# Relative-position cross-attention followed by a shared and routed expert feed-forward

A Trainium2 kernel in raw Bass, and a series of changes to it. Each change is traced through the code, then its result is given.

The kernel normalizes and projects 8192 tokens in 16 groups of 512, attends in four quads of four heads with a relative-position term, and keeps the residual stream in `acc`. It then runs a shared gated feed-forward over the groups and a routed one over 39 sorted tiles of 256 rows, the routed part standing between the two halves of the shared part. Each up product uses high and low parts of both operands: the scalar engine makes the high part of the routed weights and rows, the vector engine subtracts to get the low part, and the tensor engine sums three matmuls per bank. For each chunk the gate product goes to PSUM bank `c % 2` and the up product to bank `2 + c % 2`; the scalar engine applies Gelu and the vector engine multiplies. The engines run separate instruction streams over buffers of two or four slots, and counting semaphores order them.

## The inputs

The reference program's inputs, by name, type and shape:

~~~text
x: float32 [128, 64, 128]
ctx_1024: float32 [128, 64, 128]
L0_xattn_wq: float32 [128, 128]
L0_xattn_bq: float32 [128]
L0_xattn_wk: float32 [128, 128]
L0_xattn_bk: float32 [128]
L0_xattn_wv: float32 [128, 128]
L0_xattn_bv: float32 [128]
L0_xattn_wo: float32 [128, 128]
L0_xattn_bo: float32 [128]
L0_xattn_rel_emb: float32 [129, 8]
L0_ffn_w1s: float32 [128, 512]
L0_ffn_w2s: float32 [128, 512]
L0_ffn_w3s: float32 [512, 128]
L0_ffn_W1: float32 [8, 128, 512]
L0_ffn_W2: float32 [8, 128, 512]
L0_ffn_W3: float32 [8, 512, 128]
L0_ffn_Wg: float32 [128, 8]
~~~

## The kernel

This version passes the check below. Parts that the changes do not touch are left out, as marked.

~~~python
from contextlib import ExitStack
import concourse.bass as bass
from concourse import mybir
P = 128
F32 = mybir.dt.float32
F32R = mybir.dt.float32r
I32 = mybir.dt.int32
ALU = mybir.AluOpType
ACT = mybir.ActivationFunctionType
AX = mybir.AxisListType.X
BATCHES, SEQ, DIM = 128, 64, 128
HEADS, HEAD = 16, 8
TOKENS = BATCHES * SEQ
TILES = TOKENS // P
GROUP_TILES = 4
GTOK = GROUP_TILES * P
GB = GTOK // SEQ
GROUPS = TOKENS // GTOK
QUADS, QH = HEADS // 4, 4
MAX_REL = 64
NREL = 2 * MAX_REL
INTER = 512
IC = INTER // P
EXPERTS = 8
RTILE = 256
ROUTED_TILES = TOKENS // RTILE + EXPERTS - 1
EPS = 1e-5
SCALE = float(HEAD) ** -0.5
POS_BANKS = 2 * SEQ // 4
FRONT = GROUPS // 2
def xattn_moe(nc, x, ctx_1024, wq, bq, wk, bk, wv, bv, wo, bo, rel_emb, w1s, w2s, w3s, W1, W2, W3, Wg, out):
    x_rows = x.rearrange("b s d -> (b s) d").rearrange("(n t p) d -> n p t d", t=GROUP_TILES, p=P)
    ctx_rows = ctx_1024.rearrange("b s d -> (b s) d").rearrange("(n t p) d -> n p t d", t=GROUP_TILES, p=P)
    out_rows = out.rearrange("b s d -> (b s) d").rearrange("(n t p) d -> n p t d", t=GROUP_TILES, p=P)
    k_d = nc.dram_tensor("k_scratch", [DIM, TOKENS], F32).ap()
    v_d = nc.dram_tensor("v_scratch", [TOKENS, DIM], F32).ap()
    attn_d = nc.dram_tensor("attn_scratch", [QUADS, GROUPS, P, 2 * SEQ], F32).ap()
    sorted_x = nc.dram_tensor("sorted_x", [ROUTED_TILES * RTILE, DIM], F32).ap()
    sorted_y = nc.dram_tensor("sorted_y", [ROUTED_TILES * RTILE, DIM], F32).ap()
    v_groups = v_d.rearrange("(n t p) d -> n p t d", t=GROUP_TILES, p=P)
    v_keys = v_d.rearrange("(n b j) c -> n j b c", b=GB, j=SEQ)
    sorted_x_tiles = sorted_x.rearrange("(k t p) d -> k p t d", t=2, p=P)
    sorted_y_tiles = sorted_y.rearrange("(k t p) d -> k p t d", t=2, p=P)
    with ExitStack() as ctx:
        def sb(name, shape, dt=F32):
            return ctx.enter_context(nc.sbuf_tensor(name, shape, dt))
        def sem(name):
            return ctx.enter_context(nc.semaphore(name))
# ... lines 49 to 52 left out
        head_mask = sb("head_mask", [P, HEADS])
        quad_mask = sb("quad_mask", [P, QH])
        sum_heads = sb("sum_heads", [P, 2, 32])
        rel_rows = sb("rel_rows", [P, HEADS, HEAD])
        rel_t = sb("rel_t", [P, NREL])
        wq_s, wk_s, wv_s, wo_s = (sb(n, [DIM, DIM]) for n in ("wq_s", "wk_s", "wv_s", "wo_s"))
# ... lines 59 to 61 left out
        w1s_s, w2s_s = sb("w1s_s", [DIM, INTER]), sb("w2s_s", [DIM, INTER])
        w3s_s = sb("w3s_s", [P, IC, DIM])
        expert_down = sb("expert_down", [P, EXPERTS])
        tile_starts = sb("tile_starts", [P, TOKENS // RTILE])
        tile_numbers = sb("tile_numbers", [P, ROUTED_TILES])
        big = sb("big", [P, 3 * TOKENS])
        pos_t = big[:, 0:2 * TOKENS].rearrange("p (r t) -> p r t", r=2)
        q_pos = big[:, 2 * TOKENS:3 * TOKENS].rearrange("p (i b) -> p i b", i=SEQ)
        acc = big[:, 0:TOKENS]
        xn2 = big[:, TOKENS:2 * TOKENS]
        xn2_t = big[:, 2 * TOKENS:3 * TOKENS]
        work = sb("work", [P, 10240])
        def ring(at, n, size):
            return work[:, at:at + n * size].rearrange("p (s f) -> p s f", s=n)
# ... lines 76 to 108 left out
        gate = ring(0, 2, GTOK)
        hidden_t = ring(1024, 2, IC * GTOK)
        rhidden_t = ring(5120, 2, IC * RTILE)
        rx = sb("rx", [P, 2, RTILE])
        ry = sb("ry", [P, 2, RTILE])
# ... lines 114 to 116 left out
        with ExitStack() as attention:
            def of_attention(name, shape):
                return attention.enter_context(nc.sbuf_tensor(name, shape, F32))
# ... lines 120 to 132 left out
        ps = ctx.enter_context(nc.psum_tensor("ps", [P, 8, 512], F32))
# ... lines 134 to 151 left out
        v_loaded = [sem(f"v_loaded{s}") for s in range(2)]
        k_expanded, k_expanded_act, v_expanded = sem("k_expanded"), sem("k_expanded_act"), sem("v_expanded")
        scored, maxed, shifted, exped = sem("scored"), sem("maxed"), sem("shifted"), sem("exped")
        prob_turned, prob_t_copied = sem("prob_turned"), sem("prob_t_copied")
        attended, den_inverted, normed = sem("attended"), sem("den_inverted"), sem("normed")
        attn_stored = [sem(f"attn_stored{s}") for s in range(2)]
        res_loaded = [sem(f"res_loaded{s}") for s in range(4)]
        biased, o_projected, x2_done = sem("biased"), sem("o_projected"), sem("x2_done")
        stats2, mv2, std2, rstd2, ln2 = (sem(n) for n in ("stats2", "mv2", "std2", "rstd2", "ln2"))
        xn3_kept, xn3_turned, xn3_t_copied = sem("xn3_kept"), sem("xn3_turned"), sem("xn3_t_copied")
        logit_made, logit_copied = sem("logit_made"), sem("logit_copied")
        route_step, ranked, routed, scattered = sem("route_step"), sem("ranked"), sem("routed"), sem("scattered")
        gate_made, up_made, gated, hidden_made = sem("gate_made"), sem("up_made"), sem("gated"), sem("hidden_made")
        down_made, added = sem("down_made"), sem("added")
        w_hi_made, w_lo_made, x_hi_made, x_lo_made = (sem(n) for n in ("w_hi_made", "w_lo_made", "x_hi_made", "x_lo_made"))
        rw_hi_made, rw_lo_made, rx_hi_made, rx_lo_made = (sem(n) for n in (
            "rw_hi_made", "rw_lo_made", "rx_hi_made", "rx_lo_made"))
        rx_loaded, up_loaded, down_loaded = ([sem(f"{n}{s}") for s in range(2)] for n in (
            "rx_loaded", "up_loaded", "down_loaded"))
        rx_turned = sem("rx_turned")
        r_gate_made = sem("r_gate_made")
        r_up_made, r_gated, r_hidden_made = sem("r_up_made"), sem("r_gated"), sem("r_hidden_made")
        r_down_made, ry_copied = sem("r_down_made"), sem("ry_copied")
        ry_stored = [sem(f"ry_stored{s}") for s in range(2)]
        y_gathered = [sem(f"y_gathered{s}") for s in range(2)]
        summed, out_stored = sem("summed"), sem("out_stored")
        N_QKV_WEIGHTS, N_WEIGHTS = 6, 9
        block = ctx.enter_context(nc.Block())
        def pairs(eng, step, first, last):
            with eng.Fori(0, (last - first) // 2) as m:
                for par in range(2):
                    step(m * 2 + (first + par), (first + par) % 2)
        def fours(eng, step, first, last):
            with eng.Fori(0, (last - first) // 4) as m:
                for par in range(4):
                    step(m * 4 + (first + par), (first + par) % 4)
        def early(n, depth=2):
            return isinstance(n, int) and n < depth
        def first_use(quad, n):
            return isinstance(quad, int) and early(n)
        def quads(eng, body):
            body(0)
            with eng.Fori(0, QUADS - 1) as m:
                body(m + 1)
        def round_of(n, slot, depth=2):
            return (n - slot) // depth + 1
        @block.sync
        def _(sp):
# ... lines 200 to 221 left out
            for h in range(0, HEADS, 4):
                sp.dma_start(rel_rows[:, h:h + 4, :],
                             rel_emb[1:NREL + 1, :].rearrange("r (a d) -> r a d", a=1).to_broadcast([NREL, 4, HEAD]),
                             ).then_inc(weights_loaded, 16)
            fours(sp, load_in, 4, GROUPS)
# ... lines 227 to 233 left out
            def load_k(quad, n, s):
                if not first_use(quad, n):
                    sp.wait_ge(k_expanded, quad * GROUPS + n - 1)
                    sp.wait_ge(k_expanded_act, quad * GROUPS + n - 1)
                sp.dma_start(k_g[:, s, :], k_d[:, bass.ds(n * GTOK, GTOK)]).then_inc(k_loaded[s], 16)
            def load_pos(n, s):
                sp.dma_start(pos_g[:, s, :, :], pos_t[:, :, bass.ds(n * GTOK, GTOK)]).then_inc(pos_loaded[s], 16)
            def load_v(quad, n, s):
                if not first_use(quad, n):
                    sp.wait_ge(v_expanded, quad * GROUPS + n - 1)
                for hp in range(2):
                    sp.dma_start(v_g[hp:P:2, s, :, :],
                                 v_keys[n][:, :, bass.ds(quad * 32, 32)]).then_inc(v_loaded[s], 16)
            def store_attn(quad, n, s):
                sp.wait_ge(normed, quad * GROUPS + n + 1)
                sp.dma_start(attn_d[quad, n], attn_o[:, s, :]).then_inc(attn_stored[s], 16)
            def attend_quad(quad):
                follows = not isinstance(quad, int)
                for n in range(2):
                    load_k(quad, n, n)
# ... lines 254 to 267 left out
                def step(n, s):
                    sp.wait_ge(scored, quad * GROUPS + n - 1)
                    load_k(quad, n, s)
                    load_pos(n, s)
                    load_v(quad, n, s)
                    store_attn(quad, n - 4, s)
# ... lines 274 to 291 left out
            def expert_of(k):
                return sp.value_load(expert_i[0:1, bass.ds(k, 1)], min_val=0, max_val=EXPERTS - 1)
            def load_rows(k, s):
                sp.dma_start(rx[:, s, :].rearrange("p (t d) -> p t d", d=DIM), sorted_x_tiles[k]).then_inc(rx_loaded[s], 16)
            def load_up(e, s):
                sp.dma_start(rw1[:, s, :], W1[e]).then_inc(up_loaded[s], 16)
                sp.dma_start(rw2[:, s, :], W2[e]).then_inc(up_loaded[s], 16)
            def load_down(e, s):
                sp.dma_start(rw3[:, s, :].rearrange("p (c d) -> p c d", d=DIM),
                             W3[e].rearrange("(c p) d -> p c d", p=P)).then_inc(down_loaded[s], 16)
            def store_tile(k, s):
                sp.wait_ge(ry_copied, k + 1)
                sp.dma_start(sorted_y_tiles[k], ry[:, s, :].rearrange("p (t d) -> p t d", d=DIM)).then_inc(ry_stored[s], 16)
            def step(k, s):
                if isinstance(k, int) and k >= ROUTED_TILES - 2:
                    down_expert = expert_of(k)
                else:
                    sp.wait_ge(rx_turned, k + 1)
                    load_rows(k + 2, s)
                    up_expert, down_expert = expert_of(k + 2), expert_of(k)
                    sp.wait_ge(rw_lo_made, k * 2 + 2)
                    load_up(up_expert, s)
                if not early(k):
                    sp.wait_ge(r_down_made, k - 1)
                load_down(down_expert, s)
                if not early(k):
                    store_tile(k - 2, s)
# ... lines 319 to 334 left out
        def _(pool):
# ... lines 336 to 345 left out
            pool.affine_select(out=head_mask[:, :], in_=ones[:, 0:HEADS], compare_op=ALU.is_ge, fill=0.0,
                               base=0, pattern=[[-HEAD, HEADS]], channel_multiplier=1).then_inc(idents_made, 1)
            pool.wait_ge(idents_made, 6)
            pool.affine_select(out=head_mask[:, :], in_=head_mask[:, :], compare_op=ALU.is_ge, fill=0.0,
                               base=HEAD - 1, pattern=[[HEAD, HEADS]], channel_multiplier=-1).then_inc(idents_made, 1)
            pool.iota(expert_down[:, :], pattern=[[-1, EXPERTS]], base=EXPERTS, channel_multiplier=0,
                      allow_small_or_imprecise_dtypes=True).then_inc(idents_made, 1)
            pool.iota(tile_starts[:, :], pattern=[[RTILE, TOKENS // RTILE]], base=0, channel_multiplier=0,
                      allow_small_or_imprecise_dtypes=True).then_inc(idents_made, 1)
            pool.iota(tile_numbers[:, :], pattern=[[1, ROUTED_TILES]], base=0, channel_multiplier=0,
                      allow_small_or_imprecise_dtypes=True).then_inc(idents_made, 1)
            def turn_q(n, s):
                pool.wait_ge(q_copied, n + 1)
                pool.tensor_copy(q_pos[:, :, bass.ds(n * GB, GB)].rearrange("p i b -> p b i"),
                                 q_out[:, s, :].rearrange("p (b i) -> p b i", i=SEQ)).then_inc(q_turned, 1)
            pairs(pool, turn_q, 0, GROUPS)
            def pick_q(g, n, s):
                if not early(g):
                    pool.wait_ge(scored, g - 1)
                q = q_pos[:, :, bass.ds(n * GB, GB)].rearrange("p i b -> p b i")
                pool.tensor_tensor(q_g[:, s, :].rearrange("p (b i) -> p b i", i=SEQ), q,
                                   ones[:, 0:GTOK].rearrange("p (b i) -> p b i", i=SEQ), ALU.mult).then_inc(q_picked, 1)
# ... lines 368 to 377 left out
                def step(n, s):
                    pick_q(quad * GROUPS + n + 1, n + 1, 1 - s)
                    expand_v(quad * GROUPS + n, s)
# ... lines 381 to 408 left out
            for n in range(GROUPS):
# ... lines 410 to 412 left out
                for t in range(GROUP_TILES):
                    tt = n * GROUP_TILES + t
                    pool.indirect_dma_start(
                        out=y_in[:, s, t * DIM:(t + 1) * DIM], out_offset=None, in_=sorted_y,
                        in_offset=bass.IndirectOffsetOnAxis(ap=row_i[:, tt:tt + 1], axis=0)).then_inc(y_gathered[s], 16)
        @block.scalar
        def _(act):
            act.wait_ge(qkv_weights_loaded, 16 * N_QKV_WEIGHTS)
            def deviation(n, j, var_done, done):
                act.wait_ge(var_done, n + 1)
                act.activation(ln_std[:, j, :], ln_mv[:, j, :, 1], ACT.Sqrt, bias=eps_s[:, 0:1]).then_inc(done, 1)
            def copy_in(n, s):
                act.wait_ge(in_transposed, n + 1)
                if not early(n):
                    act.wait_ge(v_projected, n - 1)
                act.activation(xn_t[:, s, :], ps[:, 0, :], ACT.Identity).then_inc(xn_t_copied, 1)
                act.activation(ctx_t[:, s, :], ps[:, 1, :], ACT.Identity).then_inc(ctx_t_copied, 1)
# ... lines 430 to 437 left out
            def store_kv(n, s):
                act.wait_ge(k_copied, n + 1)
                act.dma_start(k_d[:, bass.ds(n * GTOK, GTOK)], k_out[:, s, :]).then_inc(kv_stored[s], 16)
                act.wait_ge(v_copied, n + 1)
                act.dma_start(v_groups[n], v_out[:, s, :].rearrange("p (t d) -> p t d", d=DIM)).then_inc(kv_stored[s], 16)
            def step(n, j, last=False):
                if not last:
                    deviation(n + 1, (j + 1) % 4, mv_done, std_done)
                copy_in(n, j % 2)
                if not early(n, 1):
                    project(n - 1, (j + 1) % 2)
                if not early(n, 2):
                    store_kv(n - 2, j % 2)
# ... lines 451 to 460 left out
            def exp(quad, n, s):
                act.wait_ge(shifted, quad * GROUPS + n + 1)
                act.activation(prob[:, s, :], prob[:, s, :], ACT.Exp, scale=SCALE).then_inc(exped, 1)
            def copy_prob_t(quad, n, s):
                act.wait_ge(prob_turned, quad * GROUPS + n + 1)
                if not first_use(quad, n):
                    act.wait_ge(attended, quad * GROUPS + n - 1)
                act.activation(prob_t[:, s, :].rearrange("p (r t) -> p r t", r=2), ps[:, 4:6, :],
                               ACT.Identity).then_inc(prob_t_copied, 1)
            def expand_k(quad, n, s):
# ... lines 471 to 473 left out
                out = k_exp[:, s, :].rearrange("p (b r j h) -> p b r j h", r=2, j=SEQ, h=2)
                for h in range(2, QH):
                    last = act.activation(out[:, :, h // 2, :, h % 2],
                                          k_g[:, s, :].rearrange("p (b j) -> p b j", j=SEQ), ACT.Identity,
                                          scale=quad_mask[:, h:h + 1])
                last.then_inc(k_expanded_act, 1)
            def attend_quad(quad):
                follows = not isinstance(quad, int)
                if follows:
                    copy_prob_t(quad - 1, GROUPS - 2, 0)
                act.wait_ge(window_made, quad + 1)
                for k in range(0, POS_BANKS, 2):
                    act.wait_ge(pos_made, quad * POS_BANKS + (k + 1))
                    i = 4 * (k % (SEQ // 4))
                    act.activation(
                        pos_t[:, k // (SEQ // 4), :].rearrange("p (b i) -> p i b", i=SEQ)[:, i:i + 4, :],
                        ps[:, k % 4, :].rearrange("p (i b) -> p i b", i=4), ACT.Identity).then_inc(pos_copied_act, 1)
                    if k == 0 and follows:
                        exp(quad - 1, GROUPS - 1, 1)
                    if k == 10 and follows:
                        copy_prob_t(quad - 1, GROUPS - 1, 1)
                    if k == 16:
# ... lines 496 to 500 left out
                def step(n, s):
                    copy_prob_t(quad, n - 2, s)
                    exp(quad, n - 1, 1 - s)
                    expand_k(quad, n + 1, 1 - s)
# ... lines 505 to 519 left out
            def turned(n, s):
                act.wait_ge(xn3_turned, n + 1)
                act.activation(xn2_t[:, bass.ds(n * GTOK, GTOK)], ps[:, 2 + s, :], ACT.Identity)
                if not early(n):
                    act.wait_ge(logit_made, n - 1)
                act.activation(xn3_t[:, s, :], ps[:, 2 + s, :], ACT.Identity).then_inc(xn3_t_copied, 1)
            def keep_xn(n, s):
                act.wait_ge(ln2, n + 1)
                act.activation(xn2[:, bass.ds(n * GTOK, GTOK)], xn3[:, s, :], ACT.Identity).then_inc(xn3_kept, 1)
            def step(n, j, last=False):
                if not last:
                    deviation(n + 1, (j + 1) % 4, mv2, std2)
                keep_xn(n, j % 2)
                turned(n, j % 2)
            deviation(0, 0, mv2, std2)
            for n in range(4):
                step(n, n)
            fours(act, step, 4, GROUPS - 4)
            for n in range(GROUPS - 4, GROUPS):
                step(n, n % 4, last=n == GROUPS - 1)
            def gelu(n, s):
                for c in range(IC):
                    act.wait_ge(gate_made, n * IC + (c + 1))
                    if not (isinstance(n, int) and n == 0 and c < 2):
                        act.wait_ge(hidden_made, n * IC + (c - 1))
                    act.activation(gate[:, c % 2, :], ps[:, c % 2, :], ACT.Gelu).then_inc(gated, 1)
            gelu(0, 0)
            gelu(1, 1)
            pairs(act, gelu, 2, FRONT)
            def high_w(k, s, m):
                act.wait_ge(up_loaded[s], round_of(k, s) * 32)
                if not early(k):
                    act.wait_ge(r_up_made, (k - 1) * IC)
                act.activation(r_up_parts[:, s, m, 0, :], (rw1, rw2)[m][:, s, :], ACT.Identity).then_inc(rw_hi_made, 1)
            def high_rx(k, s):
                act.wait_ge(rx_turned, k + 1)
                if not early(k):
                    act.wait_ge(r_up_made, (k - 1) * IC)
                act.activation(rx_hi[:, s, :], ps[:, 6, 0:RTILE], ACT.Identity).then_inc(rx_hi_made, 1)
            def expert(k, s):
                for c in range(IC):
                    act.wait_ge(r_gate_made, k * IC + (c + 1))
                    if not (isinstance(k, int) and k == 0 and c < 2):
                        act.wait_ge(r_hidden_made, k * IC + (c - 1))
                    act.activation(gate[:, c % 2, 0:RTILE], ps[:, c % 2, 0:RTILE], ACT.Gelu).then_inc(r_gated, 1)
                    if c == 1 and not (isinstance(k, int) and k == ROUTED_TILES - 1):
                        high_w(k + 1, 1 - s, 1)
                        high_rx(k + 1, 1 - s)
                if not (isinstance(k, int) and k >= ROUTED_TILES - 2):
                    high_w(k + 2, s, 0)
            high_w(0, 0, 0)
            high_w(0, 0, 1)
            high_rx(0, 0)
            high_w(1, 1, 0)
            expert(0, 0)
            pairs(act, expert, 1, ROUTED_TILES - 2)
            expert(ROUTED_TILES - 2, 1)
            expert(ROUTED_TILES - 1, 0)
            pairs(act, gelu, FRONT, GROUPS)
        @block.tensor
        def _(pe):
            pe.wait_ge(qkv_weights_loaded, 16 * N_QKV_WEIGHTS)
            pe.wait_ge(idents_made, 7)
            def turn_in(n, j):
                s = j % 2
                pe.wait_ge(ctx_loaded[j], round_of(n, j, 4) * 16)
                pe.wait_ge(ln_done, n + 1)
                if not early(n, 1):
                    pe.wait_ge(xn_t_copied, n)
                    pe.wait_ge(ctx_t_copied, n)
# ... lines 590 to 593 left out
            def project(n, s):
                pe.wait_ge(xn_t_copied, n + 1)
                pe.wait_ge(ctx_t_copied, n + 1)
                if not early(n, 1):
                    pe.wait_ge(q_copied, n)
                    pe.wait_ge(k_copied, n)
                    pe.wait_ge(v_copied, n)
                pe.matmul(ps[:, 2, :], wq_s[:, :], xn_t[:, s, :], start=True, stop=True).then_inc(q_projected, 1)
                pe.matmul(ps[:, 3, :], wk_s[:, :], ctx_t[:, s, :], start=True, stop=True).then_inc(k_projected, 1)
                for t in range(GROUP_TILES):
                    last = pe.matmul(ps[:, 4, t * P:(t + 1) * P], ctx_t[:, s, t * P:(t + 1) * P], wv_s[:, :],
                                     start=True, stop=True)
                last.then_inc(v_projected, 1)
            turn_in(0, 0)
            def step(n, j):
                turn_in(n + 1, (j + 1) % 4)
                project(n, j % 2)
# ... lines 611 to 622 left out
            def score(quad, n, s):
# ... lines 624 to 630 left out
                for t in range(GROUP_TILES):
                    bank, c = 2 * s + t // 2, 256 * (t % 2)
                    for pair in range(2):
                        pe.matmul(ps[:, bank, c + P * pair:c + P * pair + P], pos_g[:, s, pair, t * P:(t + 1) * P],
                                  ident[:, :], start=(t % 2 == 0 and pair == 0), stop=False, is_transpose=True,
                                  skip_group_check=True)
                    for b in range(2):
                        last = pe.matmul(ps[64 * b:64 * b + 64, bank, c:c + 256],
                                         q_g[:, s, t * P + 64 * b:t * P + 64 * b + 64],
                                         k_exp[:, s, (2 * t + b) * 256:(2 * t + b + 1) * 256],
                                         start=False, stop=True, skip_group_check=True)
                last.then_inc(scored, 1)
            def turn_prob(quad, n, s):
                g = quad * GROUPS + n
                pe.wait_ge(exped, g + 1)
                if not (first_use(quad, n) and n == 0):
                    pe.wait_ge(prob_t_copied, g)
                for pair in range(2):
# ... lines 649 to 672 left out
            def attend_quad(quad):
                follows = not isinstance(quad, int)
                pe.wait_ge(window_made, quad + 1)
                for k in range(POS_BANKS):
                    if k >= 4:
                        copied = pos_copied_act if k % 2 == 0 else pos_copied_dve
                        pe.wait_ge(copied, quad * (POS_BANKS // 2) + ((k - 4) // 2 + 1))
                    elif follows and k % 2 == 0:
                        pe.wait_ge(shifted, quad * GROUPS - 1 + k // 2)
                    pair, i0 = k // (SEQ // 4), 4 * (k % (SEQ // 4))
                    for i in range(i0, i0 + 4):
                        lo = MAX_REL - 1 - i
                        last = pe.matmul(ps[:, k % 4, (i - i0) * P:(i - i0 + 1) * P],
                                         rel_win[:, pair, lo:lo + SEQ, :].rearrange("p j h -> p (j h)"), q_pos[:, i, :],
                                         start=True, stop=True)
                    last.then_inc(pos_made, 1)
                    if k == 7 and follows:
                        turn_prob(quad - 1, GROUPS - 1, 1)
                if follows:
# ... lines 692 to 698 left out
                def step(n, s):
                    score(quad, n, s)
                    turn_prob(quad, n - 1, 1 - s)
                    attend(quad, n - 2, s)
# ... lines 703 to 711 left out
            def project_out(n, j):
# ... lines 713 to 716 left out
                for t in range(GROUP_TILES):
                    last = pe.matmul(ps[:, s, t * DIM:(t + 1) * DIM], attn_in[:, j, t * P:(t + 1) * P], wo_s[:, :],
                                     start=True, stop=True)
                last.then_inc(o_projected, 1)
            def turn_xn(n, s):
# ... lines 722 to 727 left out
            def make_logits(n, s):
                pe.wait_ge(xn3_t_copied, n + 1)
                if not early(n):
                    pe.wait_ge(logit_copied, n - 1)
                for t in range(GROUP_TILES):
                    last = pe.matmul(ps[:, 4 + s, t * P:(t + 1) * P], xn3_t[:, s, t * P:(t + 1) * P], wg_s[:, :],
                                     start=True, stop=True)
                last.then_inc(logit_made, 1)
            def step(n, j):
                project_out(n, j)
                if not early(n, 2):
                    turn_xn(n - 2, j % 2)
                if not early(n, 3):
                    make_logits(n - 3, (j + 1) % 2)
# ... lines 742 to 749 left out
            pe.wait_ge(ranked, 1)
            pe.matmul(ps[:, 6, 0:EXPERTS], lower[:, :], count[:, :], start=True, stop=True)
            pe.matmul(ps[:, 7, 0:EXPERTS], ones[:, 0:P], count[:, :], start=True, stop=True).then_inc(ranked, 1)
            pe.wait_ge(logit_copied, GROUPS)
            pe.wait_ge(w_lo_made, 2)
            def up(n, s):
                pe.wait_ge(x_lo_made, n + 1)
                for c in range(IC):
                    if not (isinstance(n, int) and n == 0 and c < 2):
                        pe.wait_ge(hidden_made, n * IC + (c - 1))
                    for m in range(2):
                        for i, (w_part, x_part) in enumerate(((0, x_hi), (1, x_hi), (0, x_lo))):
                            last = pe.matmul(ps[:, 2 * m + c % 2, :], up_parts[:, m, w_part, c * P:(c + 1) * P],
                                             x_part[:, s, :], start=(i == 0), stop=(i == 2))
                        last.then_inc((gate_made, up_made)[m], 1)
            def down(n, s):
                pe.wait_ge(hidden_made, n * IC + IC)
                if not early(n):
                    pe.wait_ge(added, n - 1)
                for t in range(GROUP_TILES):
                    for c in range(IC):
                        last = pe.matmul(ps[:, 4 + s, t * DIM:(t + 1) * DIM],
                                         hidden_t[:, s, c * GTOK + t * P:c * GTOK + (t + 1) * P], w3s_s[:, c, :],
                                         start=(c == 0), stop=(c == IC - 1))
                last.then_inc(down_made, 1)
            up(0, 0)
            def shared(n, s):
                up(n, s)
                down(n - 1, 1 - s)
# ... lines 779 to 787 left out
                last.then_inc(rx_turned, 1)
            def r_up(k, s, cs):
                for c in cs:
                    if c == 0:
                        pe.wait_ge(rx_lo_made, k + 1)
                        pe.wait_ge(rw_lo_made, k * 2 + 2)
                    if not (isinstance(k, int) and k == 0 and c < 2):
                        pe.wait_ge(r_hidden_made, k * IC + (c - 1))
                    for m in range(2):
                        for i, (w_part, x_part) in enumerate(((0, rx_hi), (1, rx_hi), (0, rx_lo))):
                            last = pe.matmul(ps[:, 2 * m + c % 2, 0:RTILE], r_up_parts[:, s, m, w_part, c * P:(c + 1) * P],
                                             x_part[:, s, :], start=(i == 0), stop=(i == 2))
                        last.then_inc((r_gate_made, r_up_made)[m], 1)
            def r_down(k, s, ts=(0, 1)):
                if ts[0] == 0:
                    pe.wait_ge(down_loaded[s], round_of(k, s) * 16)
                    pe.wait_ge(r_hidden_made, k * IC + IC)
                    if not early(k, 1):
                        pe.wait_ge(ry_copied, k)
                for t in ts:
                    for c in range(IC):
                        last = pe.matmul(ps[:, 4, t * DIM:(t + 1) * DIM],
                                         rhidden_t[:, s, c * RTILE + t * P:c * RTILE + (t + 1) * P],
                                         rw3[:, s, c * DIM:(c + 1) * DIM], start=(c == 0), stop=(c == IC - 1))
                if ts[-1] == 1:
                    last.then_inc(r_down_made, 1)
            pe.wait_ge(added, FRONT)
            turn_tile(0, 0)
            r_up(0, 0, range(IC))
            turn_tile(1, 1)
            def step(k, s, last=False):
                r_up(k, s, (0, 1))
                r_down(k - 1, 1 - s, (0,))
                if not last:
                    turn_tile(k + 1, 1 - s)
                r_up(k, s, (2, 3))
                r_down(k - 1, 1 - s, (1,))
            pairs(pe, step, 1, ROUTED_TILES - 2)
            step(ROUTED_TILES - 2, 1)
            step(ROUTED_TILES - 1, 0, last=True)
            r_down(ROUTED_TILES - 1, 0)
            pe.wait_ge(ry_copied, ROUTED_TILES)
# ... lines 830 to 834 left out
        def _(dve):
# ... lines 836 to 840 left out
            dve.wait_ge(sums_made, 1)
            for h in range(QH):
                dve.tensor_scalar(sum_heads[:, h // 2, HEAD * h:HEAD * h + HEAD], ones[:, 0:HEAD], parity[:, h % 2:h % 2 + 1],
                                  None, ALU.mult).then_inc(sums_made, 1)
            def statistics(n, j, x_of, stats, mv):
# ... lines 846 to 854 left out
            def inverse(n, j, std, rstd):
                dve.wait_ge(std, n + 1)
                dve.reciprocal(ln_rstd[:, j, :], ln_std[:, j, :]).then_inc(rstd, 1)
            def normalize(n, j, x_of, out_of, rstd, done):
                dve.wait_ge(rstd, n + 1)
                for t in range(GROUP_TILES):
                    last = dve.tensor_scalar(out_of(t), x_of(t), ln_mv[:, j, t, 0:1], ln_rstd[:, j, t:t + 1],
                                             ALU.subtract, ALU.mult)
                last.then_inc(done, 1)
            def stats_in(n, j):
                dve.wait_ge(in_loaded[j], round_of(n, j, 4) * 16)
                statistics(n, j, lambda t: x_in[:, j, t * DIM:(t + 1) * DIM], stats_done, mv_done)
            def norm_in(n, j):
                if not early(n):
                    dve.wait_ge(in_transposed, n - 1)
                normalize(n, j, lambda t: x_in[:, j, t * DIM:(t + 1) * DIM],
                          lambda t: xn[:, j % 2, t * DIM:(t + 1) * DIM], rstd_done, ln_done)
            def copy_v(n, s):
# ... lines 873 to 875 left out
                dve.tensor_tensor(v_out[:, s, :].rearrange("p (t d) -> p t d", d=DIM),
                                  ps[:, 4, :].rearrange("p (t d) -> p t d", d=DIM),
                                  bv_s[:, :].rearrange("p (a d) -> p a d", a=1).to_broadcast([P, GROUP_TILES, DIM]),
                                  ALU.add).then_inc(v_copied, 1)
            def step(n, j, ahead=True):
                inverse(n, j, std_done, rstd_done)
                norm_in(n, j)
                if not early(n):
                    copy_v(n - 2, j % 2)
                if ahead:
                    stats_in(n + 2, (j + 2) % 4)
# ... lines 887 to 927 left out
            def attend_quad(quad):
                follows = not isinstance(quad, int)
                if follows:
                    dve.wait_ge(k_expanded_act, quad * GROUPS)
                    dve.wait_ge(pos_made, quad * POS_BANKS)
                dve.tensor_copy(quad_mask[:, :], head_mask[:, bass.ds(quad * QH, QH)])
                for h in range(QH):
                    last = dve.tensor_scalar(rel_win[:, h // 2, :, h % 2], rel_t[:, :], head_mask[:, bass.ds(quad * QH + h, 1)],
                                             None, ALU.mult)
                last.then_inc(window_made, 1)
                if follows:
                    shift(quad - 1, GROUPS - 1, 1)
                for k in range(1, POS_BANKS, 2):
                    dve.wait_ge(pos_made, quad * POS_BANKS + (k + 1))
                    i = 4 * (k % (SEQ // 4))
                    dve.tensor_copy(
                        pos_t[:, k // (SEQ // 4), :].rearrange("p (b i) -> p i b", i=SEQ)[:, i:i + 4, :],
                        ps[:, k % 4, :].rearrange("p (i b) -> p i b", i=4)).then_inc(pos_copied_dve, 1)
                    if k == 3 and follows:
                        norm(quad - 1, GROUPS - 3, 1)
                    if k == 15:
# ... lines 949 to 957 left out
                def step(n, s):
                    expand_k(quad, n, s)
                    shift(quad, n - 1, 1 - s)
                    norm(quad, n - 3, 1 - s)
# ... lines 962 to 984 left out
            def keep_logits(n, s):
                dve.wait_ge(logit_made, n + 1)
                dve.tensor_copy(logits[:, bass.ds(n * GROUP_TILES, GROUP_TILES), :],
                                ps[:, 4 + s, :].rearrange("p (t e) -> p t e", t=GROUP_TILES)[:, :, 0:EXPERTS],
                                ).then_inc(logit_copied, 1)
            def step(n, j, ahead=True):
                inverse(n, j, std2, rstd2)
                norm2(n, j)
                if not early(n, 3):
                    keep_logits(n - 3, (j + 1) % 2)
                if ahead:
                    residual(n + 2, (j + 2) % 4)
# ... lines 997 to 1006 left out
            def then(ins):
                steps[0] += 1
                ins.then_inc(route_step, 1)
                dve.wait_ge(route_step, steps[0])
            def over_experts(a):
                return a.rearrange("p (t e) -> p t e", e=1).to_broadcast([P, TILES, EXPERTS])
# ... lines 1013 to 1026 left out
            then(dve.tensor_tensor(starts_hit, total[:, :].rearrange("p (e k) -> p e k", k=1).to_broadcast(
                [P, EXPERTS, TOKENS // RTILE]), tile_starts[:, :].rearrange("p (e k) -> p e k", e=1).to_broadcast(
                [P, EXPERTS, TOKENS // RTILE]), ALU.is_gt))
            then(dve.tensor_reduce(n_tiles[:, :], starts_hit, AX, ALU.add))
            then(dve.tensor_tensor_scan(tiles_end[:, :], ones[:, 0:EXPERTS], n_tiles[:, :], 0.0, ALU.mult, ALU.add))
# ... lines 1032 to 1046 left out
            dve.tensor_copy(expert_i[:, :], expert_f[:, :]).then_inc(routed, 1)
            dve.wait_ge(xn3_kept, GROUPS)
            def split_x(n, s):
                rows = xn2_t[:, bass.ds(n * GTOK, GTOK)]
                if not early(n):
                    dve.wait_ge(up_made, (n - 1) * IC)
                dve.tensor_copy(x_hi[:, s, :], rows).then_inc(x_hi_made, 1)
                dve.wait_ge(x_hi_made, n + 1)
                dve.tensor_tensor(x_lo[:, s, :], rows, x_hi[:, s, :].bitcast(F32), ALU.subtract).then_inc(x_lo_made, 1)
            def hidden(n, s, last=False):
                for c in range(IC):
                    dve.wait_ge(gated, n * IC + (c + 1))
                    dve.wait_ge(up_made, n * IC + (c + 1))
                    if c == 0 and not early(n):
                        dve.wait_ge(down_made, n - 1)
                    dve.tensor_tensor(hidden_t[:, s, c * GTOK:(c + 1) * GTOK], ps[:, 2 + c % 2, :], gate[:, c % 2, :],
                                      ALU.mult).then_inc(hidden_made, 1)
                if not last:
                    split_x(n + 1, 1 - s)
            def add_shared(n, s):
                dve.wait_ge(down_made, n + 1)
                rows = acc[:, bass.ds(n * GTOK, GTOK)]
                dve.tensor_tensor(rows, ps[:, 4 + s, :], rows, ALU.add).then_inc(added, 1)
            split_x(0, 0)
            hidden(0, 0)
            hidden(1, 1)
            add_shared(0, 0)
            def step(n, s):
                hidden(n, s)
                add_shared(n - 1, 1 - s)
            pairs(dve, step, 2, FRONT)
            add_shared(FRONT - 1, 1)
            def low_w(k, s, m):
                dve.wait_ge(rw_hi_made, k * 2 + (m + 1))
                dve.tensor_tensor(r_up_parts[:, s, m, 1, :], (rw1, rw2)[m][:, s, :],
                                  r_up_parts[:, s, m, 0, :].bitcast(F32), ALU.subtract).then_inc(rw_lo_made, 1)
            def low_rx(k, s):
                dve.wait_ge(rx_hi_made, k + 1)
                dve.tensor_tensor(rx_lo[:, s, :], ps[:, 6, 0:RTILE], rx_hi[:, s, :].bitcast(F32),
                                  ALU.subtract).then_inc(rx_lo_made, 1)
            def r_hidden(k, s):
                for c in range(IC):
                    dve.wait_ge(r_gated, k * IC + (c + 1))
                    dve.wait_ge(r_up_made, k * IC + (c + 1))
                    if c == 0 and not early(k):
                        dve.wait_ge(r_down_made, k - 1)
                    dve.tensor_tensor(rhidden_t[:, s, c * RTILE:(c + 1) * RTILE], ps[:, 2 + c % 2, 0:RTILE],
                                      gate[:, c % 2, 0:RTILE], ALU.mult).then_inc(r_hidden_made, 1)
                    if c == 1 and not (isinstance(k, int) and k == ROUTED_TILES - 1):
                        low_w(k + 1, 1 - s, 1)
                        low_rx(k + 1, 1 - s)
                if not (isinstance(k, int) and k >= ROUTED_TILES - 2):
                    low_w(k + 2, s, 0)
            def copy_y(k, s):
                dve.wait_ge(r_down_made, k + 1)
                if not early(k):
                    dve.wait_ge(ry_stored[s], round_of(k, s) * 16 - 16)
                dve.tensor_copy(ry[:, s, :], ps[:, 4, 0:RTILE]).then_inc(ry_copied, 1)
            def step(k, s):
                r_hidden(k, s)
                copy_y(k - 1, 1 - s)
            low_w(0, 0, 0)
            low_w(0, 0, 1)
            low_rx(0, 0)
            low_w(1, 1, 0)
            r_hidden(0, 0)
            step(1, 1)
            step(2, 0)
            pairs(dve, step, 3, ROUTED_TILES - 2)
            step(ROUTED_TILES - 2, 1)
            step(ROUTED_TILES - 1, 0)
            copy_y(ROUTED_TILES - 1, 0)
            def add_routed(n, s):
                dve.wait_ge(added, n + 1)
                dve.wait_ge(y_gathered[s], round_of(n, s) * (16 * GROUP_TILES))
                rows = acc[:, bass.ds(n * GTOK, GTOK)]
                dve.tensor_tensor(rows, rows, y_in[:, s, :], ALU.add).then_inc(summed, 1)
            def step(n, s, last=False):
                hidden(n, s, last)
                add_shared(n - 1, 1 - s)
                for k in range(2):
                    add_routed(n * 2 - (2 * FRONT + 2 - k), k)
            hidden(FRONT, 0)
            step(FRONT + 1, 1)
            pairs(dve, step, FRONT + 2, GROUPS - 2)
            step(GROUPS - 2, 0)
            step(GROUPS - 1, 1, last=True)
            add_routed(GROUPS - 2, 0)
            add_shared(GROUPS - 1, 1)
            add_routed(GROUPS - 1, 1)
_INS = ['x', 'ctx_1024', 'L0_xattn_wq', 'L0_xattn_bq', 'L0_xattn_wk', 'L0_xattn_bk', 'L0_xattn_wv', 'L0_xattn_bv',
        'L0_xattn_wo', 'L0_xattn_bo', 'L0_xattn_rel_emb', 'L0_ffn_w1s', 'L0_ffn_w2s', 'L0_ffn_w3s', 'L0_ffn_W1',
        'L0_ffn_W2', 'L0_ffn_W3', 'L0_ffn_Wg']
_OUTS = [((BATCHES, SEQ, DIM), 'float32')]
def kernel(**inputs):
    import numpy as _np
    import concourse.bacc as _bacc
    from concourse import mybir as _mybir
    from concourse.bass_utils import run_bass_kernel_spmd as _run
    nc = _bacc.Bacc("TRN2", target_bir_lowering=False, num_devices=1)
    arrays, args = {}, []
    for name in _INS:
        a = _np.ascontiguousarray(inputs[name])
        arrays[f"in_{name}_dram"] = a
        args.append(nc.dram_tensor(f"in_{name}_dram", a.shape, _mybir.dt.from_np(a.dtype), kind="ExternalInput").ap())
    for i, (shape, dtype) in enumerate(_OUTS):
        dt = _mybir.dt.from_np(_np.dtype(dtype))
        args.append(nc.dram_tensor(f"out_{i}_dram", shape, dt, kind="ExternalOutput").ap())
    xattn_moe(nc, *args)
# ... lines 1156 to 1159 left out
~~~

## The check

Each version is built for the chip and then run in the instruction-level simulator with its race detector on. The run must end, and the outputs must be finite and agree with the reference within bounds. A version can fail by a data race (a PSUM bank conflict among them), a semaphore race, a deadlock, NaN or inf, wrong values, a read of memory that it has not written, or a refusal by the build. The simulator fills memory that was never written with NaN and refuses most reads of bytes that still belong to an earlier tile.

## Change 1, to the kernel above

This one passes the check and is taken as given; a later change starts from it.

~~~diff
--- before.py
+++ after.py
@@ -169,7 +169,6 @@
         rx_loaded, up_loaded, down_loaded = ([sem(f"{n}{s}") for s in range(2)] for n in (
             "rx_loaded", "up_loaded", "down_loaded"))
         rx_turned = sem("rx_turned")
-        r_gate_made = sem("r_gate_made")
         r_up_made, r_gated, r_hidden_made = sem("r_up_made"), sem("r_gated"), sem("r_hidden_made")
         r_down_made, ry_copied = sem("r_down_made"), sem("ry_copied")
         ry_stored = [sem(f"ry_stored{s}") for s in range(2)]
@@ -539,7 +538,7 @@
                 step(n, n % 4, last=n == GROUPS - 1)
             def gelu(n, s):
                 for c in range(IC):
-                    act.wait_ge(gate_made, n * IC + (c + 1))
+                    act.wait_ge(up_made, n * IC + (c + 1))
                     if not (isinstance(n, int) and n == 0 and c < 2):
                         act.wait_ge(hidden_made, n * IC + (c - 1))
                     act.activation(gate[:, c % 2, :], ps[:, c % 2, :], ACT.Gelu).then_inc(gated, 1)
@@ -556,25 +555,21 @@
                 if not early(k):
                     act.wait_ge(r_up_made, (k - 1) * IC)
                 act.activation(rx_hi[:, s, :], ps[:, 6, 0:RTILE], ACT.Identity).then_inc(rx_hi_made, 1)
-            def expert(k, s):
+            def expert(k, s, last=False):
                 for c in range(IC):
-                    act.wait_ge(r_gate_made, k * IC + (c + 1))
+                    act.wait_ge(r_up_made, k * IC + (c + 1))
                     if not (isinstance(k, int) and k == 0 and c < 2):
                         act.wait_ge(r_hidden_made, k * IC + (c - 1))
                     act.activation(gate[:, c % 2, 0:RTILE], ps[:, c % 2, 0:RTILE], ACT.Gelu).then_inc(r_gated, 1)
-                    if c == 1 and not (isinstance(k, int) and k == ROUTED_TILES - 1):
-                        high_w(k + 1, 1 - s, 1)
-                        high_rx(k + 1, 1 - s)
-                if not (isinstance(k, int) and k >= ROUTED_TILES - 2):
-                    high_w(k + 2, s, 0)
+                    if not last and c != 3:
+                        high_rx(k + 1, 1 - s) if c == 1 else high_w(k + 1, 1 - s, c // 2)
             high_w(0, 0, 0)
             high_w(0, 0, 1)
             high_rx(0, 0)
-            high_w(1, 1, 0)
             expert(0, 0)
             pairs(act, expert, 1, ROUTED_TILES - 2)
             expert(ROUTED_TILES - 2, 1)
-            expert(ROUTED_TILES - 1, 0)
+            expert(ROUTED_TILES - 1, 0, last=True)
             pairs(act, gelu, FRONT, GROUPS)
         @block.tensor
         def _(pe):
@@ -761,7 +756,7 @@
                         for i, (w_part, x_part) in enumerate(((0, x_hi), (1, x_hi), (0, x_lo))):
                             last = pe.matmul(ps[:, 2 * m + c % 2, :], up_parts[:, m, w_part, c * P:(c + 1) * P],
                                              x_part[:, s, :], start=(i == 0), stop=(i == 2))
-                        last.then_inc((gate_made, up_made)[m], 1)
+                    last.then_inc(up_made, 1)
             def down(n, s):
                 pe.wait_ge(hidden_made, n * IC + IC)
                 if not early(n):
@@ -797,7 +792,7 @@
                         for i, (w_part, x_part) in enumerate(((0, rx_hi), (1, rx_hi), (0, rx_lo))):
                             last = pe.matmul(ps[:, 2 * m + c % 2, 0:RTILE], r_up_parts[:, s, m, w_part, c * P:(c + 1) * P],
                                              x_part[:, s, :], start=(i == 0), stop=(i == 2))
-                        last.then_inc((r_gate_made, r_up_made)[m], 1)
+                    last.then_inc(r_up_made, 1)
             def r_down(k, s, ts=(0, 1)):
                 if ts[0] == 0:
                     pe.wait_ge(down_loaded[s], round_of(k, s) * 16)
@@ -1056,13 +1051,12 @@
             def hidden(n, s, last=False):
                 for c in range(IC):
                     dve.wait_ge(gated, n * IC + (c + 1))
-                    dve.wait_ge(up_made, n * IC + (c + 1))
                     if c == 0 and not early(n):
                         dve.wait_ge(down_made, n - 1)
                     dve.tensor_tensor(hidden_t[:, s, c * GTOK:(c + 1) * GTOK], ps[:, 2 + c % 2, :], gate[:, c % 2, :],
                                       ALU.mult).then_inc(hidden_made, 1)
-                if not last:
-                    split_x(n + 1, 1 - s)
+                    if c == 0 and not last:
+                        split_x(n + 1, 1 - s)
             def add_shared(n, s):
                 dve.wait_ge(down_made, n + 1)
                 rows = acc[:, bass.ds(n * GTOK, GTOK)]
@@ -1084,37 +1078,32 @@
                 dve.wait_ge(rx_hi_made, k + 1)
                 dve.tensor_tensor(rx_lo[:, s, :], ps[:, 6, 0:RTILE], rx_hi[:, s, :].bitcast(F32),
                                   ALU.subtract).then_inc(rx_lo_made, 1)
-            def r_hidden(k, s):
+            def r_hidden(k, s, last=False):
                 for c in range(IC):
                     dve.wait_ge(r_gated, k * IC + (c + 1))
-                    dve.wait_ge(r_up_made, k * IC + (c + 1))
                     if c == 0 and not early(k):
                         dve.wait_ge(r_down_made, k - 1)
                     dve.tensor_tensor(rhidden_t[:, s, c * RTILE:(c + 1) * RTILE], ps[:, 2 + c % 2, 0:RTILE],
                                       gate[:, c % 2, 0:RTILE], ALU.mult).then_inc(r_hidden_made, 1)
-                    if c == 1 and not (isinstance(k, int) and k == ROUTED_TILES - 1):
-                        low_w(k + 1, 1 - s, 1)
-                        low_rx(k + 1, 1 - s)
-                if not (isinstance(k, int) and k >= ROUTED_TILES - 2):
-                    low_w(k + 2, s, 0)
+                    if not last and c != 3:
+                        low_rx(k + 1, 1 - s) if c == 1 else low_w(k + 1, 1 - s, c // 2)
             def copy_y(k, s):
                 dve.wait_ge(r_down_made, k + 1)
                 if not early(k):
                     dve.wait_ge(ry_stored[s], round_of(k, s) * 16 - 16)
                 dve.tensor_copy(ry[:, s, :], ps[:, 4, 0:RTILE]).then_inc(ry_copied, 1)
-            def step(k, s):
-                r_hidden(k, s)
+            def step(k, s, last=False):
+                r_hidden(k, s, last)
                 copy_y(k - 1, 1 - s)
             low_w(0, 0, 0)
             low_w(0, 0, 1)
             low_rx(0, 0)
-            low_w(1, 1, 0)
             r_hidden(0, 0)
             step(1, 1)
             step(2, 0)
             pairs(dve, step, 3, ROUTED_TILES - 2)
             step(ROUTED_TILES - 2, 1)
-            step(ROUTED_TILES - 1, 0)
+            step(ROUTED_TILES - 1, 0, last=True)
             copy_y(ROUTED_TILES - 1, 0)
             def add_routed(n, s):
                 dve.wait_ge(added, n + 1)
~~~

## Change 2, to the kernel above

~~~diff
--- before.py
+++ after.py
@@ -556,17 +556,14 @@
                 if not early(k):
                     act.wait_ge(r_up_made, (k - 1) * IC)
                 act.activation(rx_hi[:, s, :], ps[:, 6, 0:RTILE], ACT.Identity).then_inc(rx_hi_made, 1)
-            def expert(k, s):
+            def expert(k, s, last=False):
                 for c in range(IC):
-                    act.wait_ge(r_gate_made, k * IC + (c + 1))
+                    act.wait_ge(r_up_made, k * IC + (c + 1))
                     if not (isinstance(k, int) and k == 0 and c < 2):
                         act.wait_ge(r_hidden_made, k * IC + (c - 1))
                     act.activation(gate[:, c % 2, 0:RTILE], ps[:, c % 2, 0:RTILE], ACT.Gelu).then_inc(r_gated, 1)
-                    if c == 1 and not (isinstance(k, int) and k == ROUTED_TILES - 1):
-                        high_w(k + 1, 1 - s, 1)
-                        high_rx(k + 1, 1 - s)
-                if not (isinstance(k, int) and k >= ROUTED_TILES - 2):
-                    high_w(k + 2, s, 0)
+                    if not last and c != 3:
+                        high_rx(k + 1, 1 - s) if c == 1 else high_w(k + 1, 1 - s, c // 2)
             high_w(0, 0, 0)
             high_w(0, 0, 1)
             high_rx(0, 0)
~~~

The change makes `expert` wait on `r_up_made` and prepare tile `k + 1` through `high_w` and `high_rx` under a new `last` parameter, leaving its callers and the vector engine as they were. Two things are to be checked: whether each `rw_hi_made` count names the part `low_w` then reads, and whether every `up_loaded` and `rx_turned` wait in the final `expert` call can be met.

Ahead of `expert(0, 0)` the scalar engine still calls `high_w(0, 0, 0)`, `high_w(0, 0, 1)` and `high_w(1, 1, 0)`, taking `rw_hi_made` to 3. On 3 the vector engine's `low_w(1, 1, 0)` reads `r_up_parts[:, 1, 0, 0, :]`. Inside `expert(0, 0)`, `c == 0` calls `high_w(1, 1, 0)` again and rewrites those bytes. Tile 1 is early, so the waits before the rewrite are `r_up_made` at 1 and `up_loaded[1]` at 32. The first stands behind `rw_lo_made` at 2 and `rx_lo_made` at 1, which reach `low_rx(0, 0)` but not the `low_w(1, 1, 0)` after it. The rewrite races that read. Its values are equal, but it is increment 4, which `low_w(1, 1, 1)` takes for part 1, written only by increment 5.

The final `expert(ROUTED_TILES - 1, 0)` has `last` false and prepares tile 39. It needs `up_loaded[1]` at 640 where 19 tiles give 608, and `rx_turned` at 40 where 39 tiles are turned. That second fault lies at tile 38; the race, at tile 0, is met first.

Verdict: it fails with a data race.

Result: the version failed with a data race.

~~~text
RaceCondition: Single-core race (core 0)
WRITE(r_up_parts) without proper synchronization with prior op READ(r_up_parts) which is DVE instruction #1091, but this WRITE is only synchronized with DVE instructions through #1090.
Prior Instruction I-6639 : DVE TensorTensor wait:S[rw_hi_made]>=3 out=[dt.float32r@r_up_parts_set+2560:[[4096, 128], [1, 512]]] in=[dt.float32@rw1_set+512:[[1024, 128], [1, 512]], dt.float32@r_up_parts_set+2048:[[4096, 128], [1, 512]]] op=AluOpType.subtract  update:S[rw_lo_made]++1
Current Instruction I-2536 : ACT Activation wait:S[up_loaded1]>=32 out=[dt.float32r@r_up_parts_set+2048:[[4096, 128], [1, 512]]] in=[dt.float32@rw1_set+512:[[1024, 128], [1, 512]], 0, 1, 0] func=ActivationFunctionType.Identity  update:S[rw_hi_made]++1
~~~

## Change 3, on top of change 1

This one passes the check and is taken as given; later changes start from it.

~~~diff
--- before.py
+++ after.py
@@ -161,7 +161,7 @@
         xn3_kept, xn3_turned, xn3_t_copied = sem("xn3_kept"), sem("xn3_turned"), sem("xn3_t_copied")
         logit_made, logit_copied = sem("logit_made"), sem("logit_copied")
         route_step, ranked, routed, scattered = sem("route_step"), sem("ranked"), sem("routed"), sem("scattered")
-        gate_made, up_made, gated, hidden_made = sem("gate_made"), sem("up_made"), sem("gated"), sem("hidden_made")
+        up_made, gated, hidden_made = sem("up_made"), sem("gated"), sem("hidden_made")
         down_made, added = sem("down_made"), sem("added")
         w_hi_made, w_lo_made, x_hi_made, x_lo_made = (sem(n) for n in ("w_hi_made", "w_lo_made", "x_hi_made", "x_lo_made"))
         rw_hi_made, rw_lo_made, rx_hi_made, rx_lo_made = (sem(n) for n in (
~~~

## Change 4, on top of change 3

~~~diff
--- before.py
+++ after.py
@@ -1098,12 +1098,13 @@
             low_w(0, 0, 0)
             low_w(0, 0, 1)
             low_rx(0, 0)
+            low_w(1, 1, 0)
             r_hidden(0, 0)
             step(1, 1)
             step(2, 0)
             pairs(dve, step, 3, ROUTED_TILES - 2)
             step(ROUTED_TILES - 2, 1)
-            step(ROUTED_TILES - 1, 0, last=True)
+            step(ROUTED_TILES - 1, 0)
             copy_y(ROUTED_TILES - 1, 0)
             def add_routed(n, s):
                 dve.wait_ge(added, n + 1)
~~~

The change adds a `low_w(1, 1, 0)` call before `r_hidden(0, 0)` and calls the vector engine's final routed `step` without `last=True`. Two things are to be checked: whether each `rw_lo_made` count still stands for the parts that `r_up` and `load_up` wait for, and whether the `rw_hi_made` and `rx_hi_made` counts awaited in the final `r_hidden` are reached.

In the version it starts from, `r_hidden(0, 0)` already calls `low_w(1, 1, 0)` after chunk 0, because `c // 2` is 0 there. With the added call, `r_up_parts[:, 1, 0, 1, :]` is written twice. Before the second write stand `r_gated` at 1 and `rw_hi_made` at 3. Both come from the scalar engine after its wait for `r_up_made` at 1, which stands behind `rw_lo_made` at 2 and `rx_lo_made` at 1. Those reach `low_rx(0, 0)`, the instruction just ahead of the first write. No wait for `rw_lo_made` at 3 separates the two writes, so they race.

The two writes carry equal values, so by themselves they would leave a chip the right bytes. The count does harm: the repeat makes `rw_lo_made` 4, on which `r_up` for tile 1 may use a low part of `rw2` not yet made and `load_up` may overwrite slot 1.

The final `r_hidden` prepares tile 39, waiting for `rw_hi_made` at 79 and `rx_hi_made` at 40 against 78 and 39. That second fault comes after the race at tile 0.

Verdict: it fails with a data race.

Result: the version failed with a data race.

~~~text
RaceCondition: Single-core race (core 0)
WRITE(r_up_parts) without proper synchronization with prior op WRITE(r_up_parts) which is DVE instruction #1091, but this WRITE is only synchronized with DVE instructions through #1090.
Prior Instruction I-6612 : DVE TensorTensor wait:S[rw_hi_made]>=3 out=[dt.float32r@r_up_parts_set+2560:[[4096, 128], [1, 512]]] in=[dt.float32@rw1_set+512:[[1024, 128], [1, 512]], dt.float32@r_up_parts_set+2048:[[4096, 128], [1, 512]]] op=AluOpType.subtract  update:S[rw_lo_made]++1
Current Instruction I-6616 : DVE TensorTensor wait:S[rw_hi_made]>=3 out=[dt.float32r@r_up_parts_set+2560:[[4096, 128], [1, 512]]] in=[dt.float32@rw1_set+512:[[1024, 128], [1, 512]], dt.float32@r_up_parts_set+2048:[[4096, 128], [1, 512]]] op=AluOpType.subtract  update:S[rw_lo_made]++1
~~~

## Change 5, on top of change 3

~~~diff
--- before.py
+++ after.py
@@ -566,10 +566,11 @@
             high_w(0, 0, 0)
             high_w(0, 0, 1)
             high_rx(0, 0)
+            high_w(1, 1, 0)
             expert(0, 0)
             pairs(act, expert, 1, ROUTED_TILES - 2)
             expert(ROUTED_TILES - 2, 1)
-            expert(ROUTED_TILES - 1, 0, last=True)
+            expert(ROUTED_TILES - 1, 0)
             pairs(act, gelu, FRONT, GROUPS)
         @block.tensor
         def _(pe):
~~~

The change adds a `high_w(1, 1, 0)` call before `expert(0, 0)` and calls the final `expert` without `last=True`. Two things are to be checked: whether the `up_loaded` and `rx_turned` counts awaited in the final `expert` are reached, and whether each `rw_hi_made` count still stands for the `r_up_parts` part that `low_w` subtracts.

The final `expert(ROUTED_TILES - 1, 0)` runs tile 38 with `last` false, so `c == 0` calls `high_w(39, 1, 0)`, which waits for `up_loaded[1]` at `round_of(k, s) * 32`, or 640. `load_up` serves tile k + 2 and is skipped from k = 37, so slot 1 receives the 19 tiles 1, 3, up to 37, giving 608. `high_rx(39, 1)` would need `rx_turned` at 40, and tiles 0 to 38 give 39. Neither count is reached, but that is a fault of tile 38.

At tile 0, the added `high_w(1, 1, 0)` writes `r_up_parts[:, 1, 0, 0, :]` as increment 3 of `rw_hi_made`. `expert(0, 0)` calls `high_w(1, 1, 0)` again at `c == 0`. Between them the scalar engine waits for `r_up_made` at 1, which stands behind `rx_lo_made` at 1 and so reaches back to `high_rx(0, 0)`, one instruction short of the first write. `up_loaded[1]` at 32 adds nothing. The two writes race, and this is met first. Their values are equal, but the repeat is increment 4, on which `low_w(1, 1, 1)` may subtract a part that only increment 5 writes.

Verdict: it fails with a data race.

Result: the version failed with a data race.

~~~text
RaceCondition: Single-core race (core 0)
WRITE(r_up_parts) without proper synchronization with prior op WRITE(r_up_parts) which is Activation instruction #534, but this WRITE is only synchronized with Activation instructions through #533.
Prior Instruction I-2532 : ACT Activation wait:S[up_loaded1]>=32 out=[dt.float32r@r_up_parts_set+2048:[[4096, 128], [1, 512]]] in=[dt.float32@rw1_set+512:[[1024, 128], [1, 512]], 0, 1, 0] func=ActivationFunctionType.Identity  update:S[rw_hi_made]++1
Current Instruction I-2536 : ACT Activation wait:S[up_loaded1]>=32 out=[dt.float32r@r_up_parts_set+2048:[[4096, 128], [1, 512]]] in=[dt.float32@rw1_set+512:[[1024, 128], [1, 512]], 0, 1, 0] func=ActivationFunctionType.Identity  update:S[rw_hi_made]++1
~~~
